# Moving the per-expert transposes of the gathered activation slots from TensorE and ScalarE to DMA transposes on the sync queue

A Trainium2 kernel in raw Bass, reviewed for correctness before it was run.

## The reference

~~~python
import numpy as np
import jax
import jax.numpy as jnp
def _softmax(x, axis=-1):
    return jax.nn.softmax(x, axis=axis)
def _gelu(x):
    return jax.nn.gelu(x, approximate=True)
def _silu(x):
    return jax.nn.silu(x)
def _sigmoid(x):
    return jax.nn.sigmoid(x)
def _layernorm(x, axis=-1, eps=1e-05):
    m = jnp.mean(x, axis=axis, keepdims=True)
    v = jnp.var(x, axis=axis, keepdims=True)
    return (x - m) / jnp.sqrt(v + eps)
def _scatter_add(tgt, idx, src, axis=0):
    return tgt.at[idx].add(src)
def _segment_sum(src, seg, n):
    return jax.ops.segment_sum(src, seg, n)
kernel_name = 'mk_flamingo_gated_d1_seqx_r4_ab3ac4'
def setup_inputs(seed: int=0):
    np.random.seed(seed)
    _w = jnp.asarray
    def _rec_inputs():
        import jax
        import jax.numpy as jnp
        _rk = jax.random.key(seed)
        x = -7.109e-05 + 0.9999 * jax.random.normal(jax.random.fold_in(_rk, 1), (4, 512, 512), jnp.float32)
        _lenS = 512 - jax.random.randint(jax.random.fold_in(_rk, 7), (4,), 0, max(1, 512 // 4) + 1, jnp.int32)
        _lenS2 = 512 - jax.random.randint(jax.random.fold_in(_rk, 8), (4,), 0, max(1, 512 // 4) + 1, jnp.int32)
        _ctx_2048P = jax.random.normal(jax.random.fold_in(_rk, 11), (4, 16, 512), jnp.float32)
        _ctx_2048c = jax.random.dirichlet(jax.random.fold_in(_rk, 511), 0.3 * jnp.ones((16,), jnp.float32), (4, 512))
        _ctx_2048t = jnp.einsum('bsk,bkd->bsd', _ctx_2048c, _ctx_2048P)
        _ctx_2048t = _ctx_2048t * jax.lax.rsqrt(jnp.mean(jnp.square(_ctx_2048t)) + 1e-12) * 0.953939
        ctx_2048 = -3.05549e-07 + 0.0199987 * (_ctx_2048t + 0.3 * jax.random.normal(jax.random.fold_in(_rk, 611), (4, 512, 512), jnp.float32))
        _g = jax.random.normal(jax.random.fold_in(_rk, 9001), (2, 1), jnp.float32)
        _g = jnp.sign(_g) * jnp.maximum(jnp.abs(_g), 1.0) + (_g == 0) * 1.0
        g_xattn = _g[0]
        g_ffn = _g[1]
        return (x, ctx_2048, g_xattn, g_ffn)
    x, ctx_2048, g_xattn, g_ffn = _rec_inputs()
    def _L0_xattn_setup():
        import jax, jax.numpy as jnp
        import numpy as np
        FP8_MAX = 448.0
        ACT_EPS = 0.0001
        W_EPS = 1e-06
        BLK = 128
        def quant_dequant_act_1x128(x):
            E, M, K = x.shape
            xb = x.reshape(E, M, K // BLK, BLK)
            amax = jnp.max(jnp.abs(xb), axis=-1, keepdims=True)
            safe = jnp.maximum(amax, ACT_EPS)
            q = (xb * (FP8_MAX / safe)).astype(jnp.float8_e4m3fn)
            return (q.astype(jnp.float32) * (safe / FP8_MAX)).reshape(E, M, K)
        def quant_dequant_weight_128x128(w):
            E, N, K = w.shape
            wb = w.reshape(E, N // BLK, BLK, K // BLK, BLK)
            amax = jnp.max(jnp.abs(wb), axis=(2, 4), keepdims=True)
            safe = jnp.maximum(amax, W_EPS)
            q = (wb * (FP8_MAX / safe)).astype(jnp.float8_e4m3fn)
            return (q.astype(jnp.float32) * (safe / FP8_MAX)).reshape(E, N, K)
        key = jax.random.key(seed)
        kx, kw = jax.random.split(key)
        E, M, K, N = (8, 1024, 512, 512)
        x = jax.random.normal(kx, (E, M, K), dtype=jnp.float32)
        weight = jax.random.normal(kw, (E, N, K), dtype=jnp.float32) * 0.02
        return {'x': x, 'weight': weight}
    _L0_xattn_all = _L0_xattn_setup()
    _L0_xattn_in = {k: v for k, v in _L0_xattn_all.items() if k in ()}
    del _L0_xattn_all
    def _L0_ffn_setup():
        import jax, jax.numpy as jnp
        import numpy as np
        import math
        D_MODEL = 512
        D_FF = 2048
        NUM_EXPERTS = 8
        TOP_K = 2
        CAPACITY_FACTOR = 1.25
        BATCH, SEQ = (4, 512)
        def _moe_forward(x, Wg, w1, w2):
            B, T, d = x.shape
            S = B * T
            E, K = (NUM_EXPERTS, TOP_K)
            C = math.ceil(CAPACITY_FACTOR * S * K / E)
            xr = x.reshape(S, d)
            probs = jax.nn.softmax(xr @ Wg, axis=-1)
            gate_vals, expert_idx = jax.lax.top_k(probs, K)
            flat_e = expert_idx.reshape(-1)
            oh = jax.nn.one_hot(flat_e, E, dtype=jnp.int32)
            pos = jnp.sum((jnp.cumsum(oh, axis=0) - 1) * oh, axis=1)
            kept = pos < C
            i = jnp.arange(S * K)
            slot = i % K * S + i // K
            sentinel = S * K
            pos_w = jnp.where(kept, pos, C)
            dispatch_mask = jnp.full((E, C), sentinel, dtype=jnp.int32)
            dispatch_mask = dispatch_mask.at[flat_e, pos_w].set(slot.astype(jnp.int32), mode='drop')
            combine_weights = (gate_vals * kept.reshape(S, K)).T
            dispatched = xr[dispatch_mask.reshape(-1) % S].reshape(E, C, d)
            h = jax.nn.relu(jnp.einsum('ecd,edf->ecf', dispatched, w1))
            expert_out = jnp.einsum('ecf,efd->ecd', h, w2)
            rerouted = jnp.zeros((S * K + 1, d), dtype=expert_out.dtype)
            rerouted = rerouted.at[dispatch_mask.reshape(-1)].set(expert_out.reshape(-1, d))
            rerouted = rerouted[:-1].reshape(K, S, d)
            out = jnp.einsum('ks,ksm->sm', combine_weights, rerouted)
            return out.reshape(B, T, d)
        key = jax.random.key(seed)
        k1, k2, k3, k4 = jax.random.split(key, 4)
        x = jax.random.normal(k1, (BATCH, SEQ, D_MODEL), dtype=jnp.float32)
        Wg = jax.random.normal(k2, (D_MODEL, NUM_EXPERTS), dtype=jnp.float32) * 0.02
        w1 = jax.random.normal(k3, (NUM_EXPERTS, D_MODEL, D_FF), dtype=jnp.float32) * 0.02
        w2 = jax.random.normal(k4, (NUM_EXPERTS, D_FF, D_MODEL), dtype=jnp.float32) * 0.02
        return {'x': x, 'Wg': Wg, 'w1': w1, 'w2': w2}
    _L0_ffn_all = _L0_ffn_setup()
    _L0_ffn_in = {k: v for k, v in _L0_ffn_all.items() if k in ('Wg', 'w1', 'w2')}
    del _L0_ffn_all
    return {'x': x, 'ctx_2048': ctx_2048, 'g_xattn': g_xattn, 'g_ffn': g_ffn, 'L0_ffn_Wg': _L0_ffn_in['Wg'], 'L0_ffn_w1': _L0_ffn_in['w1'], 'L0_ffn_w2': _L0_ffn_in['w2']}
def reference(x, ctx_2048, g_xattn, g_ffn, L0_ffn_Wg, L0_ffn_w1, L0_ffn_w2):
    import jax
    import jax.numpy as jnp
    def _L0_xattn_ref(x, weight):
        import jax, jax.numpy as jnp
        import numpy as np
        FP8_MAX = 448.0
        ACT_EPS = 0.0001
        W_EPS = 1e-06
        BLK = 128
        def quant_dequant_act_1x128(x):
            E, M, K = x.shape
            xb = x.reshape(E, M, K // BLK, BLK)
            amax = jnp.max(jnp.abs(xb), axis=-1, keepdims=True)
            safe = jnp.maximum(amax, ACT_EPS)
            q = (xb * (FP8_MAX / safe)).astype(jnp.float8_e4m3fn)
            return (q.astype(jnp.float32) * (safe / FP8_MAX)).reshape(E, M, K)
        def quant_dequant_weight_128x128(w):
            E, N, K = w.shape
            wb = w.reshape(E, N // BLK, BLK, K // BLK, BLK)
            amax = jnp.max(jnp.abs(wb), axis=(2, 4), keepdims=True)
            safe = jnp.maximum(amax, W_EPS)
            q = (wb * (FP8_MAX / safe)).astype(jnp.float8_e4m3fn)
            return (q.astype(jnp.float32) * (safe / FP8_MAX)).reshape(E, N, K)
        xq = quant_dequant_act_1x128(x)
        wq = quant_dequant_weight_128x128(weight)
        return jnp.einsum('emk,enk->emn', xq, wq)
    def _L0_ffn_ref(x, Wg, w1, w2):
        import jax, jax.numpy as jnp
        import numpy as np
        import math
        D_MODEL = 512
        D_FF = 2048
        NUM_EXPERTS = 8
        TOP_K = 2
        CAPACITY_FACTOR = 1.25
        BATCH, SEQ = (4, 512)
        def _moe_forward(x, Wg, w1, w2):
            B, T, d = x.shape
            S = B * T
            E, K = (NUM_EXPERTS, TOP_K)
            C = math.ceil(CAPACITY_FACTOR * S * K / E)
            xr = x.reshape(S, d)
            probs = jax.nn.softmax(xr @ Wg, axis=-1)
            gate_vals, expert_idx = jax.lax.top_k(probs, K)
            flat_e = expert_idx.reshape(-1)
            oh = jax.nn.one_hot(flat_e, E, dtype=jnp.int32)
            pos = jnp.sum((jnp.cumsum(oh, axis=0) - 1) * oh, axis=1)
            kept = pos < C
            i = jnp.arange(S * K)
            slot = i % K * S + i // K
            sentinel = S * K
            pos_w = jnp.where(kept, pos, C)
            dispatch_mask = jnp.full((E, C), sentinel, dtype=jnp.int32)
            dispatch_mask = dispatch_mask.at[flat_e, pos_w].set(slot.astype(jnp.int32), mode='drop')
            combine_weights = (gate_vals * kept.reshape(S, K)).T
            dispatched = xr[dispatch_mask.reshape(-1) % S].reshape(E, C, d)
            h = jax.nn.relu(jnp.einsum('ecd,edf->ecf', dispatched, w1))
            expert_out = jnp.einsum('ecf,efd->ecd', h, w2)
            rerouted = jnp.zeros((S * K + 1, d), dtype=expert_out.dtype)
            rerouted = rerouted.at[dispatch_mask.reshape(-1)].set(expert_out.reshape(-1, d))
            rerouted = rerouted[:-1].reshape(K, S, d)
            out = jnp.einsum('ks,ksm->sm', combine_weights, rerouted)
            return out.reshape(B, T, d)
        return _moe_forward(x, Wg, w1, w2)
    x = x + jnp.tanh(g_xattn[0]) * _L0_xattn_ref(_layernorm(x, axis=-1), ctx_2048)
    x = x + jnp.tanh(g_ffn[0]) * _L0_ffn_ref(_layernorm(x, axis=-1), L0_ffn_Wg, L0_ffn_w1, L0_ffn_w2)
    return x
_drawn_inputs = setup_inputs
def setup_inputs(seed=0):
    import zlib
    import numpy as np
    out = dict(_drawn_inputs(seed))
    spreads = {}
    factors = {}
    for name, (base, spread) in spreads.items():
        noise = np.random.default_rng([zlib.crc32(name.encode()), seed]).standard_normal(out[name].shape)
        drawn = base * np.exp(spread * noise) if base else spread * noise
        out[name] = jnp.asarray(drawn.astype(out[name].dtype))
    for name, factor in factors.items():
        out[name] = (out[name] * factor).astype(out[name].dtype)
    return out
~~~

## The kernel before

This version passed the check below.

Parts that the change does not touch are left out, as marked.

~~~python
from contextlib import ExitStack
import concourse.bass as bass
from concourse import mybir
F32 = mybir.dt.float32
F16 = mybir.dt.float16
I32 = mybir.dt.int32
ALU = mybir.AluOpType
ACT = mybir.ActivationFunctionType
X = mybir.AxisListType.X
P = 128
B, T, D = 4, 512, 512
E, F = 8, 2048
S = B * T
C = 640
MT = T // P
NT = S // P
KD = D // P
NF = F // P
NS = C // P
WIDE = 512
FULL = WIDE // P
REST = C - WIDE
PART = 32
PARTS = REST // PART
ORDER = [0, 1, FULL, 2, 3]
EPS = 1e-5
FP8_MAX = 448.0
ACT_EPS, W_EPS = 1e-4, 1e-6
EXPONENT = 0x7F800000
TOP_MANTISSA = 0x00400000
SNAP = 2.0 ** 20
SNAP_MIN = 1.5 * 2.0 ** 14
W_TOP = 32.0
W_LEAST = 2.0 ** -100
GATE_SCALE = 2.0 ** 14
SKIP = 4096.0
def need(eng, sem, value):
    if not isinstance(value, int) or value > 0:
        eng.wait_ge(sem, value)
def alone(eng, sem):
    eng.sem_inc(sem, 1)
class Chain:
    def __init__(self, eng, sem, base, steps):
        self.eng, self.sem, self.base, self.steps, self.n = eng, sem, base, steps, 0
    def step(self, ins):
        ins.then_inc(self.sem, 1)
        self.n += 1
        self.eng.wait_ge(self.sem, self.base + self.n)
    def end(self):
        assert self.n == self.steps, (self.n, self.steps)
def build(nc, x, ctx_in, g_xattn, g_ffn, wg, w1, w2, out, xsplit):
    with ExitStack() as stack:
        def sb(name, shape, dt):
            return stack.enter_context(nc.sbuf_tensor(name, shape, dt))
        def ps(name, shape, dt):
            return stack.enter_context(nc.psum_tensor(name, shape, dt))
        def sem(name):
            return stack.enter_context(nc.semaphore(name))
# ... lines 59 to 69 left out
        KB = 256
        region = sb("region", [P, 102 * KB], F32)
        def cut(start_kib, kib, dt=F32):
            piece = region[:, start_kib * KB:(start_kib + kib) * KB]
            return piece if dt == F32 else piece.bitcast(dt)
        w2_split = cut(0, 32, F16).rearrange("p (h f d) -> p h f d", h=2, f=NF)
        hidden = cut(32, 40, F16).rearrange("p (h f c) -> p h f c", h=2, f=NF)
        xT = cut(72, 10, F16).rearrange("p (j c) -> p j c", j=2 * KD)
        x_slots = cut(82, 10, F16).rearrange("p (s c) -> p s c", s=NS)
        acc = cut(92, 10).rearrange("p (s d) -> p s d", s=NS)
        x_all = cut(0, 32).rearrange("p (i d) -> p i d", i=NT)
# ... lines 81 to 150 left out
        marks_ps = ps("marks_ps", [P, 512], F32)
        xT_ps = ps("xT_ps", [P, 2 * KD, P], F16)
        def products(f):
            return mm1[0][:, f % 2, :]
        rest1 = mm1[1][:, 0, :].rearrange("p (f c) -> p f c", f=NF)
        rest2 = mm1[1][:, 1, :]
        turn = [mm1[k // 2][:, k % 2, :] for k in range(KD)]
        prod = [mm2[0][:, :], mm2[1][:, :], xT_ps[:, :, :].rearrange("p j t -> p (j t)").bitcast(F32), marks_ps[:, :]]
        xT_banks = [xT_ps, mm2[0][:, :].bitcast(F16).rearrange("p (j t) -> p j t", j=2 * KD)]
        gates_ps = turn[0][0:E, :]
        logit_ps = turn[1][:, 0:MT * E].rearrange("p (m e) -> p m e", m=MT)
        within_ps = marks_ps[:, 0:NT * E].rearrange("p (i e) -> p i e", i=NT)
        total_ps = mm1[0][:, 0, 0:NT * E].rearrange("p (i e) -> p i e", i=NT)
        found_ps = marks_ps[:, 0:NS * 3].rearrange("p (s c) -> p s c", s=NS)
        names = """x_first x_rest ctx_landed consts_in w1_in0 w1_in1 w1_in2 w1_in3 w2_in0 w2_in1
        w2_in2 w2_in3 rows_out split_out split_free const_base consts tanh_ready
        x_up_ready x_upped c_up_ready c_upped x_rounded ln1 var1 std1_ready centred ctop ctop_all xq_ready cq_ready xT_turned cT_turned xqT_ready
        cqT_ready prod_done prod_read ln2 var2 std2_ready norm_scale xn_ready xn_hi split_ready
        xnT_turned xnT_ready gates_done gates_kept logits_done logits_read route exp_in exp_out chosen_ready counts_done loads_ready
        pool_passed dve_passed pe_passed picked onehot_ready found_done found_read idx_ready
        peak1_in peak1_out peak2_in peak2_out scale1_ready scale2_ready scaling
        peaked now_ready w1_hi w1_lo w2_hi w2_lo mm1_done hidden_hi hidden_done mm2_done combined
        turned_slots xT_ready rest_first rest_more rest_hi rest_lo rest2_done rest2_read rest_sum""".split()
        q = {n: sem(n) for n in names}
        w1_in = [q[f"w1_in{k}"] for k in range(KD)]
        w2_in = [q[f"w2_in{k}"] for k in range(KD)]
        x_got = [sem(f"x_got{s}") for s in range(NS)]
        acc_got = [sem(f"acc_got{s}") for s in range(NS)]
        rows_back = [sem(f"rows_back{s}") for s in range(NS)]
        LN1_STEPS, LN1_HEAD, LN2_STEPS = 19, 2, 7
        FIND_STEPS, SCALE_STEPS = 3, 3
        WF = NF // KD
        block = stack.enter_context(nc.Block())
        @block.sync
        def _(sp):
            sp.dma_start(x_all[:, 0:MT, :], x_t[:, 0:MT, :]).then_inc(q["x_first"], 16)
            sp.dma_start(cq.rearrange("p (m d) -> p m d", m=MT), ctx_t[0]).then_inc(q["ctx_landed"], 16)
            sp.dma_start(x_all[:, MT:NT, :], x_t[:, MT:NT, :]).then_inc(q["x_rest"], 16)
            def load_w1(e, after):
                for k in range(KD):
                    if after is not None:
                        sp.wait_ge(q["w1_lo"], after + k + 1)
                    sp.dma_start(w1_stage[:, k, :], w1_t[e, :, k, :]).then_inc(w1_in[k], 16)
            def load_w2(e, after):
                for k in range(KD):
                    if after is not None:
                        sp.wait_ge(q["w2_lo"], after + WF * (k + 1))
                    sp.dma_start(w2_stage[:, WF * k:WF * (k + 1), :],
                                 w2_t[e, :, WF * k:WF * (k + 1), :]).then_inc(w2_in[k], 16)
            def load_context(b):
                sp.wait_ge(q["cT_turned"], b * KD)
                sp.dma_start(cq.rearrange("p (m d) -> p m d", m=MT), ctx_t[b]).then_inc(q["ctx_landed"], 16)
            def store(b):
                sp.wait_ge(q["split_ready"], b + 1)
                sp.dma_start(out_t[b], x_all[:, bass.ds(b * MT, MT), :]).then_inc(q["rows_out"], 16)
                sp.dma_start(xsplit_t[b], xn_split.rearrange("p m h d -> p m (h d)")).then_inc(q["split_out"], 16)
                sp.wait_ge(q["split_out"], 16 * b + 16)
                sp.sem_inc(q["split_free"], 1)
            sp.sem_inc(q["split_free"], 1)
            load_context(1)
            load_w1(0, None)
            load_w2(0, None)
            with nc.sync.Fori(1, B - 1) as b:
                load_context(b + 1)
                store(b - 1)
            store(B - 2)
            store(B - 1)
            sp.wait_ge(x_got[NS - 1], 16)
            with nc.sync.Fori(0, E - 1) as e:
                load_w1(e + 1, e * KD)
                load_w2(e + 1, e * NF)
        @block.gpsimd
        def _(pool):
            pool.dma_start(wg_sb[:, :, :], wg_t).then_inc(q["consts_in"], 16)
            pool.dma_start(gains[:, 0:1], g_xattn.unsqueeze(0).broadcast_to([P, 1])).then_inc(q["consts_in"], 16)
            pool.dma_start(gains[:, 1:2], g_ffn.unsqueeze(0).broadcast_to([P, 1])).then_inc(q["consts_in"], 16)
            for t, v in ((ident32, 0.0), (ident16, 0.0), (before, 0.0), (ones16, 1.0), (lower_e, 0.0)):
                last = nc.gpsimd.memset(t[:], v)
            last.then_inc(q["const_base"], 1)
            pool.wait_ge(q["const_base"], 1)
            for t in (ident32, ident16):
                nc.gpsimd.affine_select(out=t[:, :], in_=t[:, :], compare_op=ALU.not_equal, fill=1.0, base=0,
                                        pattern=[[-1, P]], channel_multiplier=1)
            nc.gpsimd.affine_select(out=before[:, :], in_=before[:, :], compare_op=ALU.is_ge, fill=1.0, base=0,
                                    pattern=[[-1, P]], channel_multiplier=1)
            nc.gpsimd.affine_select(out=lower_e[:, :, :], in_=lower_e[:, :, :], compare_op=ALU.is_ge, fill=1.0,
                                    base=0, pattern=[[-1, E], [1, E]], channel_multiplier=0)
            nc.gpsimd.iota(slot_iota[:, :], [[1, C]], base=0, channel_multiplier=0,
                           allow_small_or_imprecise_dtypes=True)
            nc.gpsimd.iota(marks[:, :, :, 0], [[0, E], [P, NT]], base=1, channel_multiplier=1,
                           allow_small_or_imprecise_dtypes=True).then_inc(q["consts"], 1)
            def context_peaks(b):
                pool.wait_ge(q["ctop"], b + 1)
                alone(pool, q["pool_passed"])
                nc.gpsimd.partition_all_reduce(c_all[:, :], c_top[:, :], P,
                                               bass.bass_isa.ReduceOp.max).then_inc(q["ctop_all"], 1)
            def low_rows(b):
                pool.wait_ge(q["xn_hi"], b + 1)
                alone(pool, q["pool_passed"])
                nc.gpsimd.tensor_tensor(xn_split[:, :, 1, :], xn[:, :, :], xn_split[:, :, 0, :],
                                        ALU.subtract).then_inc(q["split_ready"], 1)
            def context_up(b):
                pool.wait_ge(q["c_up_ready"], b + 1)
                alone(pool, q["pool_passed"])
                parts = cq.rearrange("p (j d) -> p j d", d=P)
                nc.gpsimd.tensor_tensor(parts, parts, c_up[:, :].unsqueeze(2).broadcast_to([P, MT * KD, P]),
                                        ALU.mult).then_inc(q["c_upped"], 1)
            for b in range(2):
                context_peaks(b)
                context_up(b)
            with nc.gpsimd.Fori(1, B - 1) as b:
                context_peaks(b + 1)
                context_up(b + 1)
                low_rows(b - 1)
            def weight_peak(j, n):
                pool.wait_ge(q[f"peak{j + 1}_in"], n + 1)
                alone(pool, q["pool_passed"])
                nc.gpsimd.partition_all_reduce(peak_all[:, j:j + 1], peak[:, j:j + 1], P,
                                               bass.bass_isa.ReduceOp.max).then_inc(q[f"peak{j + 1}_out"], 1)
            def gather_x(n):
                pool.wait_ge(q["idx_ready"], n + 1)
                alone(pool, q["pool_passed"])
                for s in range(NS):
                    pool.indirect_dma_start(
                        x_slots[:, s, :], None, xsplit,
                        bass.IndirectOffsetOnAxis(ap=row_next[:, s:s + 1], axis=0)).then_inc(x_got[s], 16)
            def gather_acc():
                for s in range(NS):
                    pool.indirect_dma_start(
                        acc[:, s, :], None, out_rows,
                        bass.IndirectOffsetOnAxis(ap=row_next[:, s:s + 1], axis=0)).then_inc(acc_got[s], 16)
            def scatter(e, s):
                pool.wait_ge(q["combined"], e * NS + ORDER.index(s) + 2)
                alone(pool, q["pool_passed"])
                pool.indirect_dma_start(
                    out_rows, bass.IndirectOffsetOnAxis(ap=back_now[:, s:s + 1], axis=0), acc[:, s, :], None,
                    bounds_check=S - 1, oob_is_err=False).then_inc(rows_back[s], 16)
            low_rows(B - 2)
            weight_peak(0, 0)
            low_rows(B - 1)
            weight_peak(1, 0)
            pool.wait_ge(q["rows_out"], 16 * B)
            pool.wait_ge(q["split_out"], 16 * B)
            gather_x(0)
            gather_acc()
            with nc.gpsimd.Fori(0, E - 1) as e:
                weight_peak(0, e + 1)
                gather_x(e + 1)
                scatter(e, ORDER[0])
                weight_peak(1, e + 1)
                for s in ORDER[1:]:
                    scatter(e, s)
                for s in range(NS):
                    pool.wait_ge(rows_back[s], 16 * e + 16)
                    alone(pool, q["pool_passed"])
                gather_acc()
            for s in ORDER:
                scatter(E - 1, s)
            for s in range(NS):
                pool.wait_ge(rows_back[s], 16 * E)
        @block.tensor
        def _(pe):
# ... lines 313 to 327 left out
            def attend(b):
                for m in range(MT):
                    need(pe, q["prod_read"], (b - 1) * MT + m + 1)
                    for k in range(KD):
                        mm = pe.matmul(prod[m], xqT[:, k, m * P:(m + 1) * P], cqT[:, k, :],
                                       start=(k == 0), stop=(k == KD - 1))
                    mm.then_inc(q["prod_done"], 1)
            def turn_logits(b):
                pe.wait_ge(q["gates_kept"], b + 1)
                alone(pe, q["pe_passed"])
                for m in range(MT):
                    mm = pe.transpose(logit_ps[:, m, :], gates[:, m * P:(m + 1) * P], ident32[0:E, 0:E])
                mm.then_inc(q["logits_done"], 1)
            def router(b, first=False):
                pe.wait_ge(q["xn_ready"], b + 1)
                for k in range(KD):
# ... lines 344 to 346 left out
                pe.wait_ge(q["xnT_ready"], b * KD + KD)
                if not first:
                    turn_logits(b - 1)
                for k in range(KD):
# ... lines 351 to 360 left out
            pe.wait_ge(q["consts_in"], 48)
            router(0, first=True)
            with nc.tensor.Fori(2, B) as b:
                logits_taken(b - 2)
# ... lines 365 to 368 left out
            router(B - 1)
            logits_taken(B - 1)
            turn_logits(B - 1)
            pe.wait_ge(q["chosen_ready"], 1)
            flat = chosen16[:, :, :].rearrange("p i e -> p (i e)")
            pe.matmul(marks_ps[:, 0:NT * E], before[:, :], flat, start=True, stop=True)
            pe.matmul(mm1[0][:, 0, 0:NT * E], ones16[:, :], flat, start=True, stop=True).then_inc(q["counts_done"], 1)
            def find(n, i):
                if i == 0:
                    pe.wait_ge(q["found_read"], n + 1)
                pe.wait_ge(q["onehot_ready"], n * NT + i + 1)
                for s in range(NS):
                    mm = pe.matmul(found_ps[:, s, :], onehot[:, i % 2, s * P:(s + 1) * P], marks_now[:, i, :],
                                   start=(i == 0 and s == 0), stop=(i == NT - 1), skip_group_check=True)
                mm.then_inc(q["found_done"], 1)
            def turn_slots(n, s, into=xT_ps, free=None):
                pe.wait_ge(x_got[s], 16 * n + 16)
                need(pe, q["xT_ready"], n * NS + s if free is None else free)
                for j in range(2 * KD):
                    mm = pe.transpose(into[:, j, :], x_slots[:, s, j * P:(j + 1) * P], ident16[:, :])
                mm.then_inc(q["turned_slots"], 1)
            for i in range(NT):
                find(0, i)
            for s in range(NS):
                turn_slots(0, s, xT_banks[s % 2], s - 1)
            PASSES = ((0, 0), (0, 1), (1, 0))
            def first_rest(c, step=None):
                start = WIDE + PART * c
                for f in range(NF):
                    for k in range(KD):
                        for wh, xh in PASSES:
                            mm = pe.matmul(rest1[:, f, :], w1_split[:, wh, k, f * P:(f + 1) * P],
                                           xT[:, xh * KD + k, bass.ds(start, PART)],
                                           start=(k == 0 and wh + xh == 0), stop=(k == KD - 1 and wh == 1))
                    if step is not None:
                        step(f)
                return mm
            def second(e, s, last, first=0, end=NF, extra=None):
                if first == 0:
                    pe.wait_ge(q["combined"], e * NS + (1 if s < 2 else ORDER.index(s - 2) + 2))
                for f in range(first, end):
                    if s == 0:
                        pe.wait_ge(q["w2_lo"], e * NF + f + 1)
                        pe.wait_ge(q["hidden_done"], e * NF + f + 3)
                    if not last and s >= 2 and f % 4 == 2:
                        n = (s - 2) * 4 + f // 4
                        if n < NS:
                            turn_slots(e + 1, n)
                    for hh, wh in PASSES:
                        mm = pe.matmul(mm2[s % 2][:, :], hidden[:, hh, f, s * P:(s + 1) * P], w2_split[:, wh, f, :],
                                       start=(f == 0 and hh + wh == 0), stop=(f == NF - 1 and hh == 1))
                if end == NF:
                    mm.then_inc(q["mm2_done"], 1)
            def bump(name):
                pe.matmul(rest2[:, 0:E], ident16[:, :], ones16[:, 0:E], start=True, stop=True).then_inc(q[name], 1)
            def no_rest(e, last):
                pe.wait_ge(q["rest2_read"], e + 1)
                bump("rest_first")
                for c in range(1, PARTS):
                    bump("rest_more")
                bump("rest2_done")
                second(e, 1, last)
            def some_rest(e, last):
                pe.wait_ge(q["rest_lo"], e * PARTS + 1)
                def with_second(f):
                    if f % 2 == 1:
                        second(e, 1, last, f // 2, f // 2 + 1)
                first_rest(0, with_second).then_inc(q["rest_first"], 1)
            def small_rest(e, last):
                pe.wait_ge(q["rest2_read"], e + 1)
                for c in range(1, PARTS):
                    bump("rest_more")
                second(e, 1, last, NF // 2, NF)
                pe.wait_ge(q["rest_lo"], e * PARTS + 2)
                for f in range(0, NF, PARTS):
                    for hh, wh in PASSES:
                        for g in range(PARTS):
                            mm = pe.matmul(rest2[PART * g:PART * (g + 1), :], hidden[:, hh, f + g, WIDE:WIDE + PART],
                                           w2_split[:, wh, f + g, :], start=(f == 0 and hh + wh == 0),
                                           stop=(f + PARTS >= NF and hh == 1))
                mm.then_inc(q["rest2_done"], 1)
            def large_rest(e, last):
                with nc.tensor.Fori(1, PARTS) as c:
                    pe.wait_ge(q["rest_lo"], e * PARTS + c + 1)
                    first_rest(c).then_inc(q["rest_more"], 1)
                second(e, 1, last, NF // 2, NF)
                pe.wait_ge(q["rest2_read"], e + 1)
                pe.wait_ge(q["rest_lo"], e * PARTS + PARTS + 1)
                for f in range(NF):
                    for hh, wh in PASSES:
                        mm = pe.matmul(rest2, hidden[:, hh, f, WIDE:C], w2_split[:, wh, f, :],
                                       start=(f == 0 and hh + wh == 0), stop=(f == NF - 1 and hh == 1))
                mm.then_inc(q["rest2_done"], 1)
            def expert(e, last):
                pe.wait_ge(q["w1_lo"], e * KD + KD)
                pe.wait_ge(q["xT_ready"], e * NS + NS)
                for f in range(NF):
                    pe.wait_ge(q["hidden_done"], e * NF + f + 1)
                    for k in range(KD):
                        for wh, xh in PASSES:
                            mm = pe.matmul(products(f), w1_split[:, wh, k, f * P:(f + 1) * P], xT[:, xh * KD + k, 0:WIDE],
                                           start=(k == 0 and wh + xh == 0), stop=(k == KD - 1 and wh == 1))
                    mm.then_inc(q["mm1_done"], 1)
                    if not last:
                        find(e + 1, f)
                    if f == 1:
                        load = pe.value_load(loads[0:1, bass.ds(e, 1)], min_val=0, max_val=S)
                second(e, 0, last)
                with pe.If(load <= WIDE):
                    no_rest(e, last)
                with pe.Else():
# ... lines 480 to 487 left out
            with nc.tensor.Fori(0, E - 1) as e:
                expert(e, False)
            expert(E - 1, True)
        @block.scalar
        def _(act):
            act.sem_inc(q["logits_read"], 1)
            def x_tile(b, m):
                return x_all[:, bass.ds(b * MT + m, 1), :].rearrange("p o d -> p (o d)")
            def split_w1(n, k):
                act.wait_ge(q["scale1_ready"], n + 1)
                nc.scalar.activation(w1_split[:, 0, k, :], w1_stage[:, k, :], ACT.Copy,
                                     scale=w_scale[:, 0:1]).then_inc(q["w1_hi"], 1)
            def copy_turned(b, turned, done, dst):
                for k in range(KD):
                    act.wait_ge(turned, b * KD + k + 1)
                    nc.scalar.activation(dst[:, k, :], turn[k], ACT.Copy).then_inc(done, 1)
            def centre(b):
                act.wait_ge(q["var1"], b + 1)
                nc.scalar.activation(std[:, :], var_eps[:, :], ACT.Sqrt).then_inc(q["std1_ready"], 1)
                for m in range(MT):
# ... lines 508 to 510 left out
            def normalise(b):
                act.wait_ge(q["var2"], b + 1)
                nc.scalar.activation(std_b[:, :], var_eps2[:, :], ACT.Sqrt).then_inc(q["std2_ready"], 1)
                act.wait_ge(q["norm_scale"], b + 1)
                need(act, q["split_ready"], b)
                for m in range(MT):
                    last = nc.scalar.activation(xn[:, m, :], x_tile(b, m), ACT.Identity, bias=shift[:, m:m + 1],
                                                scale=rstd_b[:, m:m + 1])
                last.then_inc(q["xn_ready"], 1)
            def halve(b):
                act.wait_ge(q["split_free"], b + 1)
                act.wait_ge(q["xn_ready"], b + 1)
                nc.scalar.activation(xn_split[:, :, 0, :], xn[:, :, :], ACT.Copy).then_inc(q["xn_hi"], 1)
            def keep_gates(b):
                act.wait_ge(q["gates_done"], b + 1)
                nc.scalar.activation(gates, gates_ps, ACT.Copy).then_inc(q["gates_kept"], 1)
            def keep_logits(b):
                act.wait_ge(q["logits_done"], b + 1)
                nc.scalar.activation(logits[:, bass.ds(b * MT, MT), :], logit_ps, ACT.Copy).then_inc(q["logits_read"], 1)
            def up(b):
                act.wait_ge(q["x_up_ready"], b + 1)
                for j in range(MT * KD):
                    last = nc.scalar.activation(xq[:, j * P:(j + 1) * P], xq[:, j * P:(j + 1) * P], ACT.Copy,
                                                scale=x_up[:, j // KD, j % KD:j % KD + 1])
                last.then_inc(q["x_upped"], 1)
            def down(b):
                act.wait_ge(q["x_rounded"], b + 1)
                for j in range(MT * KD):
                    last = nc.scalar.activation(xq[:, j * P:(j + 1) * P], xq[:, j * P:(j + 1) * P], ACT.Copy,
                                                scale=x_deq[:, j // KD, j % KD:j % KD + 1])
                last.then_inc(q["xq_ready"], 1)
                copy_turned(b, q["xT_turned"], q["xqT_ready"], xqT)
            centre(0)
            up(0)
            act.wait_ge(q["consts_in"], 48)
            nc.scalar.activation(tanhs[:, :], gains[:, :], ACT.Tanh).then_inc(q["tanh_ready"], 1)
            down(0)
# ... lines 548 to 561 left out
                if b < B - 1:
                    up(b + 1)
                copy_turned(b - 1, q["xnT_turned"], q["xnT_ready"], xnT)
            normalise(B - 1)
            keep(B - 2)
            copy_turned(B - 1, q["xnT_turned"], q["xnT_ready"], xnT)
            halve(B - 1)
            split_w1(0, 0)
            keep(B - 1)
            keep_logits(B - 1)
            split_w1(0, 1)
            act.wait_ge(q["exp_in"], 1)
            nc.scalar.activation(prob[:, :, :], prob[:, :, :], ACT.Exp).then_inc(q["exp_out"], 1)
            split_w1(0, 2)
            split_w1(0, 3)
            def copy_slots(n, s, bank=xT_ps):
                act.wait_ge(q["turned_slots"], n * NS + s + 1)
                nc.scalar.activation(xT[:, :, s * P:(s + 1) * P], bank[:, :, :], ACT.Copy).then_inc(q["xT_ready"], 1)
            for s in range(NS):
                copy_slots(0, s, xT_banks[s % 2])
            def expert(e, last):
                for f in range(NF):
                    act.wait_ge(q["mm1_done"], e * NF + f + 1)
                    nc.scalar.activation(hidden[:, 0, f, 0:WIDE], products(f), ACT.Relu).then_inc(q["hidden_hi"], 1)
                    if f == 0:
                        act.wait_ge(q["scale2_ready"], e + 1)
                    nc.scalar.activation(w2_split[:, 0, f, :], w2_stage[:, f, :], ACT.Copy,
                                         scale=w_scale[:, 1:2]).then_inc(q["w2_hi"], 1)
                for c in range(PARTS):
                    if c == 0:
                        act.wait_ge(q["rest_first"], e + 1)
                    else:
                        act.wait_ge(q["rest_more"], e * (PARTS - 1) + c)
                    act.wait_ge(q["rest_lo"], e * PARTS + c + 1)
                    nc.scalar.activation(hidden[:, 0, :, WIDE + PART * c:WIDE + PART * (c + 1)], rest1,
                                         ACT.Relu).then_inc(q["rest_hi"], 1)
                if not last:
                    for s in range(KD):
                        split_w1(e + 1, s)
                    for s in range(NS):
                        copy_slots(e + 1, s)
            with nc.scalar.Fori(0, E - 1) as e:
                expert(e, False)
            expert(E - 1, True)
        @block.vector
        def _(dve):
            V = nc.vector
            dve.sem_inc(q["hidden_done"], 2)
            dve.sem_inc(q["combined"], 1)
            dve.sem_inc(q["found_read"], 1)
            dve.sem_inc(q["rest_lo"], 1)
            dve.sem_inc(q["rest2_read"], 1)
            def x_tile(b, m):
                return x_all[:, bass.ds(b * MT + m, 1), :].rearrange("p o d -> p (o d)")
            def over(ap, n):
                return ap.unsqueeze(len(ap.shape)).broadcast_to(list(ap.shape) + [n])
            def blocks(ap):
                return ap.rearrange("p (j d) -> p j d", d=P)
            def round_fp8(ch, data, done=None):
# ... lines 621 to 624 left out
                last = V.tensor_tensor(data, data, snap, ALU.subtract)
                if done is None:
                    ch.step(last)
                else:
                    last.then_inc(done, 1)
            def refine(ch, var, start, work, result):
# ... lines 631 to 635 left out
            def context_top(b):
                dve.wait_ge(q["ctx_landed"], 16 * b + 16)
                V.tensor_reduce(c_top[:, :], blocks(cq), X, ALU.max, apply_absolute_value=True).then_inc(q["ctop"], 1)
            def statistics(b, landed):
                ch = Chain(dve, q["ln1"], b * LN1_STEPS, LN1_HEAD)
# ... lines 641 to 643 left out
                ch.step(last)
                alone(dve, q["dve_passed"])
                for m in range(MT):
                    last = V.bn_aggr(mv[:, m, :], bn[:, m, :])
# ... lines 648 to 651 left out
            def quantise(b):
# ... lines 653 to 662 left out
                ch.step(V.tensor_reduce(top.rearrange("p m k -> p (m k)"), blocks(xq), X, ALU.max,
                                        apply_absolute_value=True))
                ch.step(V.tensor_tensor(top, top, over(rstd[:, :], KD), ALU.mult))
                ch.step(V.tensor_scalar(x_safe[:, :, :], top, ACT_EPS, None, ALU.max))
# ... lines 667 to 681 left out
            def residual(b, context=None):
# ... lines 683 to 687 left out
                dve.wait_ge(q["prod_read"], b * MT + MT)
                alone(dve, q["dve_passed"])
                for m in range(MT):
                    last = V.bn_stats(bn2[:, m, :], x_tile(b, m))
                ch.step(last)
                alone(dve, q["dve_passed"])
                for m in range(MT):
                    last = V.bn_aggr(mv2[:, m, :], bn2[:, m, :])
                ch.step(last)
                V.tensor_scalar(var_eps2[:, :], mv2[:, :, 1], EPS, None, ALU.add).then_inc(q["var2"], 1)
                if context is not None:
                    context_top(context)
                dve.wait_ge(q["std2_ready"], b + 1)
# ... lines 701 to 718 left out
            def peak_w1(n, i):
                if i % (NF // KD) == 0:
                    dve.wait_ge(w1_in[i // (NF // KD)], 16 * n + 16)
                part = w1_stage[:, i // (NF // KD), :].rearrange("p (j f) -> p j f", j=NF // KD)[:, i % (NF // KD), :]
                return V.tensor_reduce(top1[:, i:i + 1], part, X, ALU.max, apply_absolute_value=True)
            def peak_w2(n, k):
                dve.wait_ge(w2_in[k], 16 * n + 16)
                return V.tensor_reduce(top2[:, k:k + 1], w2_stage[:, WF * k:WF * (k + 1), :].rearrange(
                    "p f d -> p (f d)"), X, ALU.max, apply_absolute_value=True)
            def low_w1(n, k):
                dve.wait_ge(q["w1_hi"], n * KD + k + 1)
# ... lines 730 to 798 left out
            def pick(n, steps):
# ... lines 800 to 802 left out
                dve.wait_ge(q["picked"], steps)
            def onehot_tile(n, i, free):
                if free is not None:
                    dve.wait_ge(q["found_done"], free)
                V.tensor_scalar(onehot[:, i % 2, :], slot_iota[:, :], slot_now[:, i:i + 1], None,
                                ALU.is_equal).then_inc(q["onehot_ready"], 1)
# ... lines 809 to 830 left out
            def expert(e, last):
                n = e + 1
                if not last:
                    pick(n, e + 4)
                    onehot_tile(n, 0, n * NT - 1)
                for f in range(NF):
                    if not last and f + 1 < NT:
                        onehot_tile(n, f + 1, n * NT + f)
                    dve.wait_ge(q["hidden_hi"], e * NF + f + 1)
# ... lines 840 to 842 left out
                    V.scalar_tensor_tensor(w2_split[:, 1, f, :], w2_stage[:, f, :], w_scale[:, 1:2],
                                           w2_split[:, 0, f, :], ALU.mult, ALU.subtract).then_inc(q["w2_lo"], 1)
                    if not last:
                        ins = peak_w1(n, f)
                        if f == NF - 1:
# ... lines 848 to 850 left out
                def combine(s):
                    dve.wait_ge(q["mm2_done"], e * FULL + s + 1)
                    V.scalar_tensor_tensor(acc[:, s, :], mm2[s % 2][:, :], gate_now[:, s:s + 1], acc[:, s, :],
                                           ALU.mult, ALU.add).then_inc(q["combined"], 1)
                def low_rest(c):
                    dve.wait_ge(q["rest_hi"], e * PARTS + c + 1)
                    piece = slice(WIDE + PART * c, WIDE + PART * (c + 1))
                    V.scalar_tensor_tensor(hidden[:, 1, :, piece], rest1, 0.0, hidden[:, 0, :, piece],
                                           ALU.max, ALU.subtract).then_inc(q["rest_lo"], 1)
                def combine_rest():
                    dve.wait_ge(q["rest2_done"], e + 1)
                    ch = Chain(dve, q["rest_sum"], e * PARTS, PARTS)
                    ch.step(V.scalar_tensor_tensor(acc[:, FULL, :], rest2, gate_rest[:, 1:2], acc[:, FULL, :],
# ... lines 864 to 871 left out
                    ch.end()
                    dve.wait_ge(q["combined"], e * NS + ORDER.index(FULL) + 2)
                    alone(dve, q["rest2_read"])
                for s in range(NS):
# ... lines 876 to 910 left out
_INS = ["x", "ctx_2048", "g_xattn", "g_ffn", "L0_ffn_Wg", "L0_ffn_w1", "L0_ffn_w2"]
def kernel(**inputs):
# ... lines 913 to 917 left out
    for name in _INS:
        a = np.ascontiguousarray(inputs[name])
        arrays["in_" + name] = a
        args.append(nc.dram_tensor("in_" + name, a.shape, mybir.dt.from_np(a.dtype), kind="ExternalInput").ap())
    args.append(nc.dram_tensor("out_0", (B, T, D), F32, kind="ExternalOutput").ap())
    args.append(nc.dram_tensor("x_split", (S, 2 * D), F16, kind="Internal").ap())
# ... lines 924 to 926 left out
~~~

## The change

For experts 1 to 7, the gathered fp16 slots are turned into `xT` by `dma_start_transpose` on the sync engine, so TensorE no longer interleaves transposes with the second matmul and ScalarE no longer evacuates them. Expert 0 keeps the TensorE and ScalarE route. One semaphore per slot, `xT_in[s]`, rises by 16 per expert whichever route filled the slot. TensorE waits on it before reading `xT`, and the gather of the next expert's rows waits on it before overwriting `x_slots`.

~~~diff
--- before.py
+++ after.py
@@ -169,14 +169,15 @@
         xnT_turned xnT_ready gates_done gates_kept logits_done logits_read route exp_in exp_out chosen_ready counts_done loads_ready
         pool_passed dve_passed pe_passed picked onehot_ready found_done found_read idx_ready
         peak1_in peak1_out peak2_in peak2_out scale1_ready scale2_ready scaling
         peaked now_ready w1_hi w1_lo w2_hi w2_lo mm1_done hidden_hi hidden_done mm2_done combined
-        turned_slots xT_ready rest_first rest_more rest_hi rest_lo rest2_done rest2_read rest_sum""".split()
+        turned_slots sp_passed rest_first rest_more rest_hi rest_lo rest2_done rest2_read rest_sum""".split()
         q = {n: sem(n) for n in names}
         w1_in = [q[f"w1_in{k}"] for k in range(KD)]
         w2_in = [q[f"w2_in{k}"] for k in range(KD)]
         x_got = [sem(f"x_got{s}") for s in range(NS)]
         acc_got = [sem(f"acc_got{s}") for s in range(NS)]
+        xT_in = [sem(f"xT_in{s}") for s in range(NS)]
         rows_back = [sem(f"rows_back{s}") for s in range(NS)]
         LN1_STEPS, LN1_HEAD, LN2_STEPS = 19, 2, 7
         FIND_STEPS, SCALE_STEPS = 3, 3
         WF = NF // KD
@@ -214,12 +215,22 @@
                 load_context(b + 1)
                 store(b - 1)
             store(B - 2)
             store(B - 1)
+            def turn_slots(n):
+                sp.wait_ge(q["mm1_done"], n * NF)
+                for s in range(NS):
+                    if s == FULL:
+                        sp.wait_ge(q["rest_first"], n)
+                        sp.wait_ge(q["rest_more"], n * (PARTS - 1))
+                    sp.wait_ge(x_got[s], 16 * n + 16)
+                    alone(sp, q["sp_passed"])
+                    sp.dma_start_transpose(xT[:, :, s * P:(s + 1) * P], x_slots[:, s, :]).then_inc(xT_in[s], 16)
             sp.wait_ge(x_got[NS - 1], 16)
             with nc.sync.Fori(0, E - 1) as e:
                 load_w1(e + 1, e * KD)
                 load_w2(e + 1, e * NF)
+                turn_slots(e + 1)
         @block.gpsimd
         def _(pool):
             pool.dma_start(wg_sb[:, :, :], wg_t).then_inc(q["consts_in"], 16)
             pool.dma_start(gains[:, 0:1], g_xattn.unsqueeze(0).broadcast_to([P, 1])).then_inc(q["consts_in"], 16)
@@ -266,10 +277,13 @@
                 pool.wait_ge(q[f"peak{j + 1}_in"], n + 1)
                 alone(pool, q["pool_passed"])
                 nc.gpsimd.partition_all_reduce(peak_all[:, j:j + 1], peak[:, j:j + 1], P,
                                                bass.bass_isa.ReduceOp.max).then_inc(q[f"peak{j + 1}_out"], 1)
-            def gather_x(n):
+            def gather_x(n, first=False):
                 pool.wait_ge(q["idx_ready"], n + 1)
+                if not first:
+                    for s in range(NS):
+                        pool.wait_ge(xT_in[s], 16 * n)
                 alone(pool, q["pool_passed"])
                 for s in range(NS):
                     pool.indirect_dma_start(
                         x_slots[:, s, :], None, xsplit,
@@ -290,9 +304,9 @@
             low_rows(B - 1)
             weight_peak(1, 0)
             pool.wait_ge(q["rows_out"], 16 * B)
             pool.wait_ge(q["split_out"], 16 * B)
-            gather_x(0)
+            gather_x(0, first=True)
             gather_acc()
             with nc.gpsimd.Fori(0, E - 1) as e:
                 weight_peak(0, e + 1)
                 gather_x(e + 1)
@@ -380,18 +394,19 @@
                 for s in range(NS):
                     mm = pe.matmul(found_ps[:, s, :], onehot[:, i % 2, s * P:(s + 1) * P], marks_now[:, i, :],
                                    start=(i == 0 and s == 0), stop=(i == NT - 1), skip_group_check=True)
                 mm.then_inc(q["found_done"], 1)
-            def turn_slots(n, s, into=xT_ps, free=None):
-                pe.wait_ge(x_got[s], 16 * n + 16)
-                need(pe, q["xT_ready"], n * NS + s if free is None else free)
+            def turn_slots(s, into):
+                pe.wait_ge(x_got[s], 16)
+                if s >= 2:
+                    pe.wait_ge(xT_in[s - 2], 16)
                 for j in range(2 * KD):
                     mm = pe.transpose(into[:, j, :], x_slots[:, s, j * P:(j + 1) * P], ident16[:, :])
                 mm.then_inc(q["turned_slots"], 1)
             for i in range(NT):
                 find(0, i)
             for s in range(NS):
-                turn_slots(0, s, xT_banks[s % 2], s - 1)
+                turn_slots(s, xT_banks[s % 2])
             PASSES = ((0, 0), (0, 1), (1, 0))
             def first_rest(c, step=None):
                 start = WIDE + PART * c
                 for f in range(NF):
@@ -409,12 +424,8 @@
                 for f in range(first, end):
                     if s == 0:
                         pe.wait_ge(q["w2_lo"], e * NF + f + 1)
                         pe.wait_ge(q["hidden_done"], e * NF + f + 3)
-                    if not last and s >= 2 and f % 4 == 2:
-                        n = (s - 2) * 4 + f // 4
-                        if n < NS:
-                            turn_slots(e + 1, n)
                     for hh, wh in PASSES:
                         mm = pe.matmul(mm2[s % 2][:, :], hidden[:, hh, f, s * P:(s + 1) * P], w2_split[:, wh, f, :],
                                        start=(f == 0 and hh + wh == 0), stop=(f == NF - 1 and hh == 1))
                 if end == NF:
@@ -429,8 +440,9 @@
                 bump("rest2_done")
                 second(e, 1, last)
             def some_rest(e, last):
                 pe.wait_ge(q["rest_lo"], e * PARTS + 1)
+                pe.wait_ge(xT_in[FULL], 16 * e + 16)
                 def with_second(f):
                     if f % 2 == 1:
                         second(e, 1, last, f // 2, f // 2 + 1)
                 first_rest(0, with_second).then_inc(q["rest_first"], 1)
@@ -460,9 +472,10 @@
                                        start=(f == 0 and hh + wh == 0), stop=(f == NF - 1 and hh == 1))
                 mm.then_inc(q["rest2_done"], 1)
             def expert(e, last):
                 pe.wait_ge(q["w1_lo"], e * KD + KD)
-                pe.wait_ge(q["xT_ready"], e * NS + NS)
+                for s in range(FULL):
+                    pe.wait_ge(xT_in[s], 16 * e + 16)
                 for f in range(NF):
                     pe.wait_ge(q["hidden_done"], e * NF + f + 1)
                     for k in range(KD):
                         for wh, xh in PASSES:
@@ -573,13 +586,12 @@
             act.wait_ge(q["exp_in"], 1)
             nc.scalar.activation(prob[:, :, :], prob[:, :, :], ACT.Exp).then_inc(q["exp_out"], 1)
             split_w1(0, 2)
             split_w1(0, 3)
-            def copy_slots(n, s, bank=xT_ps):
-                act.wait_ge(q["turned_slots"], n * NS + s + 1)
-                nc.scalar.activation(xT[:, :, s * P:(s + 1) * P], bank[:, :, :], ACT.Copy).then_inc(q["xT_ready"], 1)
             for s in range(NS):
-                copy_slots(0, s, xT_banks[s % 2])
+                act.wait_ge(q["turned_slots"], s + 1)
+                nc.scalar.activation(xT[:, :, s * P:(s + 1) * P], xT_banks[s % 2][:, :, :],
+                                     ACT.Copy).then_inc(xT_in[s], 16)
             def expert(e, last):
                 for f in range(NF):
                     act.wait_ge(q["mm1_done"], e * NF + f + 1)
                     nc.scalar.activation(hidden[:, 0, f, 0:WIDE], products(f), ACT.Relu).then_inc(q["hidden_hi"], 1)
@@ -597,10 +609,8 @@
                                          ACT.Relu).then_inc(q["rest_hi"], 1)
                 if not last:
                     for s in range(KD):
                         split_w1(e + 1, s)
-                    for s in range(NS):
-                        copy_slots(e + 1, s)
             with nc.scalar.Fori(0, E - 1) as e:
                 expert(e, False)
             expert(E - 1, True)
         @block.vector
~~~

## The check

The check is the build for the chip, then a run in the instruction-level simulator with its race detector on. The run must end, and the outputs must be finite and agree with the reference within bounds. The ways it can end:

A. it passes
B. a data race: two accesses to the same memory (SBUF, PSUM or DRAM) that nothing orders, a PSUM bank conflict among them
C. a semaphore race: a wait that different increments can meet, or an increment or clear that is not ordered with a wait and can change what the wait sees
D. deadlock or hang: instructions wait on each other for ever, whether the build finds the cycle, the simulator stops, or the run times out
E. NaN or inf turns up in an output or on the way
F. wrong values: finite, but they differ from the reference by more than the check allows
G. a read of memory that was never written or still holds another tile's data, or an access out of bounds
H. the build refuses the kernel: no space, an operand or instruction that the hardware rules do not allow, or a check of the builder such as low-precision accumulation
I. the chip stops the program with an error

## The review, before the run

**`xT` rewritten while TensorE reads it.** Columns 0 to 511 are read only by the first matmul. `sp.wait_ge(q["mm1_done"], n * NF)` covers all 16 blocks of expert n-1, since the increment sits on each block's last matmul.

Columns 512 to 639 are read by `first_rest`. Slot 4 waits for `rest_first >= n` and `rest_more >= 3n`. `no_rest` gives 1 + 3 bumps. `small_rest` gives the real `rest_first` plus 3 bumps. `large_rest` signals each of its three trips. All paths balance.

Slots 0 to 3 may land while `first_rest` still reads columns 512 and up. The bytes are disjoint but the strided ranges interleave. `hidden` already has such concurrent strided writes and reads, so this should be accepted.

**`xT` read before it is filled.** PE waits on `xT_in[0..3] >= 16e+16` before the first matmul, and on `xT_in[FULL]` in `some_rest`. `no_rest` never reads slot 4. The counts fit: 16 from ScalarE plus 7 × 16 makes 128, which is what expert 7 waits for.

**`x_slots`.** The transpose waits on `x_got[s] >= 16n+16`. `gather_x(n)` waits for all five `xT_in[s] >= 16n`, so slots are not overwritten while being read. For n = 1 the chain is PE transpose, `turned_slots`, ScalarE copy, `xT_in`, gather.

**Mixed increments on `xT_in`.** ScalarE adds 16 once, then DMAs add 16 each. For slots 0 to 3 the first DMA follows PE's wait through `mm1_done`. PE may skip slot 4's wait, but the DMA still follows `x_got[4] >= 32`, whose gather waited for `xT_in[4] >= 16`. The same chain keeps successive slot-4 DMAs apart. No wait can be met by a later increment.

**`row_next` after the lost PE wait.** PE used to wait for all five slots, which also ordered VectorE's rewrite of the indices after the gather. That order survives. From expert 1 on, SP waits for every `x_got` of expert e before issuing `load_w1(e+1)`, and VectorE's `peak_w1` waits for that load during expert e, before the finds can finish; for expert 0, PE's own `turn_slots` calls still wait for all five `x_got` before the finds of expert 1.

**PSUM.** Initial transposes alternate `xT_ps` and `mm2[0]`. `xT_in[s - 2]` frees each bank. Expert 0 waits for slots 0 to 3, so slot 3's copy has left `mm2[0]` before `second` writes it. `xT_ps` is not written again in the expert phase.

**ScalarE running earlier into the next expert.** Its `hidden` and `w2_split` writes still follow that expert's `mm1_done`, which comes after the earlier reads in PE order.

**Deadlock.** SP in `turn_slots(e+1)` needs expert e's first and rest matmuls and `gather_x(e+1)`. Those need `w1(e+1)` and `w2(e+1)`, already issued in the same trip. `w1(e+2)` is wanted only in expert e+1. There is no cycle.

**Layout and operands.** The source is [128, 1024] and the destination [128, 8, 128], both fp16. Slot starts are 256-byte steps. The Trainium skill's DMA page asks for 2-byte data, an SBUF destination, 32-byte alignment, a partition count that is a multiple of 16, and issue from SP or ACT. All hold. All transposes use one stream, so they cannot corrupt another. The intended mapping is `out[p, j, c] = in[c, 128j + p]`, matching the old PE loop. Bits move unchanged, so numerics stay as before.

**Least trusted place.** ScalarE's `.then_inc(xT_in[s], 16)` on a semaphore that DMAs later use. The skill's overview says compute semaphores go up by 1, and its DMA page wants a dedicated semaphore that is 0 at first DMA use. The order is sound and the value stays a multiple of 16, so only a builder or encoding rule could object. The three-dimensional output of `dma_start_transpose` is second: the visible code has no earlier use of it.

Chances: A 63%, B 7%, C 7%, D 3%, E 1%, F 5%, G 1%, H 12%, I 1%.

Forecast: A

## The result

The version failed with a semaphore race.

~~~text
SemaphoreRace: The program ends on core 0 but no engine of the core is ordered after these semaphore increments. Wait for each on core 0 before the program ends (a plain Pool drain also waits for Pool's own DMAs):
  semaphore $205 xT_in4: SP (I-203) (incremented it to 128)
~~~

## The repair

A later version passed the same check. Against the failing version:

~~~diff
--- before.py
+++ after.py
@@ -212,22 +212,25 @@
             load_w1(0, None)
             load_w2(0, None)
             with nc.sync.Fori(1, B - 1) as b:
                 load_context(b + 1)
                 store(b - 1)
             store(B - 2)
             store(B - 1)
             def turn_slots(n):
                 sp.wait_ge(q["mm1_done"], n * NF)
+                alone(sp, q["sp_passed"])
                 for s in range(NS):
                     if s == FULL:
                         sp.wait_ge(q["rest_first"], n)
+                        alone(sp, q["sp_passed"])
                         sp.wait_ge(q["rest_more"], n * (PARTS - 1))
+                        alone(sp, q["sp_passed"])
                     sp.wait_ge(x_got[s], 16 * n + 16)
                     alone(sp, q["sp_passed"])
                     sp.dma_start_transpose(xT[:, :, s * P:(s + 1) * P], x_slots[:, s, :]).then_inc(xT_in[s], 16)
             sp.wait_ge(x_got[NS - 1], 16)
             with nc.sync.Fori(0, E - 1) as e:
                 load_w1(e + 1, e * KD)
                 load_w2(e + 1, e * NF)
                 turn_slots(e + 1)
         @block.gpsimd
@@ -435,19 +438,18 @@
             def no_rest(e, last):
                 pe.wait_ge(q["rest2_read"], e + 1)
                 bump("rest_first")
                 for c in range(1, PARTS):
                     bump("rest_more")
                 bump("rest2_done")
                 second(e, 1, last)
             def some_rest(e, last):
                 pe.wait_ge(q["rest_lo"], e * PARTS + 1)
-                pe.wait_ge(xT_in[FULL], 16 * e + 16)
                 def with_second(f):
                     if f % 2 == 1:
                         second(e, 1, last, f // 2, f // 2 + 1)
                 first_rest(0, with_second).then_inc(q["rest_first"], 1)
             def small_rest(e, last):
                 pe.wait_ge(q["rest2_read"], e + 1)
                 for c in range(1, PARTS):
                     bump("rest_more")
                 second(e, 1, last, NF // 2, NF)
@@ -481,18 +483,19 @@
                         for wh, xh in PASSES:
                             mm = pe.matmul(products(f), w1_split[:, wh, k, f * P:(f + 1) * P], xT[:, xh * KD + k, 0:WIDE],
                                            start=(k == 0 and wh + xh == 0), stop=(k == KD - 1 and wh == 1))
                     mm.then_inc(q["mm1_done"], 1)
                     if not last:
                         find(e + 1, f)
                     if f == 1:
                         load = pe.value_load(loads[0:1, bass.ds(e, 1)], min_val=0, max_val=S)
                 second(e, 0, last)
+                pe.wait_ge(xT_in[FULL], 16 * e + 16)
                 with pe.If(load <= WIDE):
                     no_rest(e, last)
                 with pe.Else():
                     some_rest(e, last)
                     with pe.If(load <= WIDE + PART):
                         small_rest(e, last)
                     with pe.Else():
                         large_rest(e, last)
                 second(e, 2, last)
~~~

## Which parts matter

Each of these was run through the same check:

- only the part of the repair at lines 221 to 221 (from `for s in range(NS):`) of the failing version: failed with a semaphore race, as before
- only the part of the repair at lines 224 to 225 (from `sp.wait_ge(q["rest_more"], n * (PARTS - 1))`) of the failing version: failed with a semaphore race, as before
- only the part of the repair at lines 444 to 444 (from `pe.wait_ge(xT_in[FULL], 16 * e + 16)`) of the failing version: failed with a semaphore race, as before
- only the part of the repair at lines 490 to 490 (from `with pe.If(load <= WIDE):`) of the failing version: passed the check

## Why

The fault is that the last DMA completion on one semaphore is waited for in only one branch.

Before the change, `pe.wait_ge(q["xT_ready"], e * NS + NS)` made TensorE wait for all five slots of every expert. The change replaced it with `for s in range(FULL):` around `pe.wait_ge(xT_in[s], 16 * e + 16)`, which covers slots 0 to 3. Slot 4's wait, `pe.wait_ge(xT_in[FULL], 16 * e + 16)`, moved into `some_rest`. That function is called only in the `pe.Else()` of `pe.If(load <= WIDE)`.

The number in the message can be counted out. ScalarE raises `xT_in[4]` once, to 16. SP's `nc.sync.Fori(0, E - 1)` makes seven trips and calls `turn_slots(e + 1)` for n = 1 to 7. Each call adds 16 to slot 4, so n = 7 takes it from 112 to 128. That is the "incremented it to 128" of the message.

Two places wait on this semaphore in the expert phase:

- `gather_x(n)` waits for `16 * n` on all five slots, whichever branch TensorE took. Its largest n is 7, so its largest value is 112. This covers the slot-4 increments for experts 0 to 6, and no gather follows expert 7.
- `some_rest(7)` would wait for 128, but `no_rest(7)` does not wait on it at all.

When expert 7 takes `no_rest`, nothing is ordered after the last increment and the program ends with it unobserved. Slots 0 to 3 are not reported because the loop at the head of `expert` waits for 128 unconditionally. The message does not print which branch expert 7 took. That it was `no_rest` is inferred: with `some_rest` TensorE would have waited for 128.

The repair that counts is the line added in front of `with pe.If(load <= WIDE):`, namely `pe.wait_ge(xT_in[FULL], 16 * e + 16)` on every path. Alone it passed the check. It is a real ordering: TensorE cannot leave expert 7 before slot 4's transpose has landed. It adds no cycle. For expert 0, ScalarE fills slot 4 from transposes that precede the expert phase. For a later expert e, SP's slot-4 transpose depends on work of expert e-1, on the weight loads issued before it and on the gather of expert e, and none of these waits for TensorE to pass this line in expert e.

The other parts do not remove the fault. Deleting the wait in `some_rest` alone failed as before. That deletion is tidying, since the hoisted wait makes the inner one redundant. The `alone(sp, q["sp_passed"])` lines after the `mm1_done`, `rest_first` and `rest_more` waits also failed as before when tried in their two parts. The check did not need them, since the hoisted wait passed without them. What else they might serve is not shown.

A single wait for `xT_in[FULL]` at 128 near the end of one engine's program should also satisfy the message (not run).

## On a chip

By the code the outputs would not suffer from this fault: on the failing path `no_rest` never reads slot 4 of `xT`, and no later gather overwrites `x_slots`. The kernel could in principle finish with the transfer or its semaphore increments still outstanding, although all of expert 7's main matmuls come after the first four slots are ready. Whether a late write or increment would disturb a following program is not settled by anything shown.

## The review in hindsight

The review had the right pieces but did not take them to the end of the program. It wrote "16 from ScalarE plus 7 × 16 makes 128, which is what expert 7 waits for." That holds unconditionally for slots 0 to 3 only. For slot 4 the wait sits inside `some_rest`.

It did notice that "PE may skip slot 4's wait", and added "The same chain keeps successive slot-4 DMAs apart." That is right as far as it goes, but the chain runs through the next `gather_x` and so says nothing of the last trip. The last call is `gather_x(7)`, which waits for 112, so the seventh transpose has no successor to observe it.

The question asked was whether a wait could be met by the wrong increment. Whether every increment has some wait after it, on both branches and on the last trip, was not asked. Both facts stand in the printed code. Which branch expert 7 takes depends on a load value read at run time, so the code shows the gap but does not by itself show that this run meets it. The worry named as least trusted, ScalarE's increment of 16 on a semaphore shared with DMAs, was accepted by the check: the passing repair keeps it. The check's run is in a simulator, so this does not settle how a chip treats it.

## What to carry to other kernels

When a completion semaphore replaces an unconditional wait, list the final value it reaches and find the wait that covers that value on every branch. A wait by the next trip's producer can cover the completions of earlier trips, but not that of the last. If the data is needed in one branch only, the transfer must still be waited for when the other branch runs, for example by placing the wait before the branch.
